# A change to a kernel

A Trainium2 kernel in raw Bass. Each change is traced through the code before it is run; then its result is given, and at the end why.

## The inputs

The reference program's inputs, by name, type and shape:

~~~text
L0_attn_x: float32 [8, 512, 256]
L0_attn_w_qkv: float32 [256, 768]
L0_attn_w_out: float32 [256, 256]
L0_attn_decay_param: float32 [16]
L0_ffn_router_w: float32 [32, 256]
L0_ffn_router_b: float32 [32]
L0_ffn_gate_w: float32 [32, 192, 256]
L0_ffn_up_w: float32 [32, 192, 256]
L0_ffn_down_w: float32 [32, 256, 192]
L0_ffn_shared_gate_w: float32 [192, 256]
L0_ffn_shared_up_w: float32 [192, 256]
L0_ffn_shared_down_w: float32 [256, 192]
~~~

## The kernel

This version passes the check below. Parts that the changes do not touch are left out, as marked.

~~~python
import concourse.bass as bass
from concourse import mybir
from contextlib import ExitStack
def moe_block(nc, x, w_qkv, w_out, decay_param, router_w, router_b, gate_w, up_w, down_w,
              shared_gate_w, shared_up_w, shared_down_w, w_late, out):
    f32, f16, i32, u32 = mybir.dt.float32, mybir.dt.float16, mybir.dt.int32, mybir.dt.uint32
    ALU = mybir.AluOpType
    ACT = mybir.ActivationFunctionType
    AX = mybir.AxisListType
    P = 128
    NB, S, H = x.shape
    T = NB * S
    NT = T // P
    TS = S // P
    HC = H // P
    HEADS = decay_param.shape[0]
    D = H // HEADS
    E, I, _ = gate_w.shape
    K = 4
# ... lines 20 to 22 left out
    GU = 2 * I
    GUW = HC * 2 * GU
    DNW = 4 * H
    EW = GUW + DNW
    NE = E + 1
    PREP = 3
    EARLY = PREP * NB
    ROUTED = T * K // P + E - 1
    TILES = NT + ROUTED
# ... lines 32 to 37 left out
    ROW = 2 * H + 32
    ID_AT, SHARE_AT, EXP_AT = 2 * H, 2 * H + 8, 2 * H + 16
# ... lines 40 to 42 left out
    with ctx:
# ... lines 44 to 47 left out
        def sem(name):
            return ctx.enter_context(nc.semaphore(name))
# ... lines 50 to 52 left out
        acc = [nc.dram_tensor(f"acc{n}_scratch", [T + P, H], f32, kind="Internal").ap() for n in range(ACCS)]
# ... lines 54 to 61 left out
        W = sb("W", [P, NE * EW], f16)
        LATE = (NE - EARLY) * EW // 2
        late = W[:, EARLY * EW:NE * EW].bitcast(f32)
        ARENA = 8448
        arena = sb("arena", [P, ARENA], f32)[:, :]
        def carver(region, size):
            at = [0]
            def carve(words):
                a = at[0]
                at[0] += words
                assert at[0] <= size, (at[0], size)
                return region[:, a:at[0]]
            return carve
        carve = carver(late, LATE)
        xnT = carve(HC * S).rearrange("p (c t) -> p c t", c=HC)
        wqkv_sb = carve(HC * 3 * H).rearrange("p (c n) -> p c n", c=HC)
        wout_sb = carve(HC * H).rearrange("p (c n) -> p c n", c=HC)
        kv = [carve(S) for _ in range(HC)]
        kphi = [carve(S) for _ in range(HC)]
        qks = [carve(S) for _ in range(HC)]
        qphi = [carve(S) for _ in range(HC)]
        ksum = [carve(S) for _ in range(HC)]
        kvsum = [carve(S) for _ in range(HC)]
        attn_words = carve(HC * S)
        attnT = attn_words.rearrange("p (c t) -> p c t", c=HC)
        rden_rows = attn_words.rearrange("p (j h) -> p j h", j=TS)
        xn = carve(TS * H).rearrange("p (j h) -> p j h", j=TS)
        blockones_at = carve(P)
        rden = carve(TS * HEADS)
        carve = carver(arena, ARENA)
        gu_nat = carve(PREP * 3 * H).rearrange("p (e m h) -> p e m h", e=PREP, m=3)
        dn_nat = carve(PREP * HC * (I + IC)).rearrange("p (e c i) -> p e c i", e=PREP, c=HC)
        row_words = carve(TS * H).rearrange("p (j h) -> p j h", j=TS)
        rows = row_words.bitcast(f16)
        x_sb = [carve(TS * H).rearrange("p (j h) -> p j h", j=TS) for _ in range(2)]
# ... lines 97 to 106 stand in the diff
        counts, tiles, tile_end = carve(E), carve(E), carve(E)
        at_end, step_up = carve(E), carve(E)
        ended = [carve(E) for _ in range(2)]
        half_word = carve(I)
        matched, share, token = carve(DEEP * K), carve(DEEP), carve(DEEP).bitcast(i32)
        STAGED = PREP * (3 * H + HC * (I + IC))
        carve = carver(arena[:, STAGED:], ARENA - STAGED)
        y_sb = [carve(H) for _ in range(ROUND)]
        xg_words = [carve(ROW // 2) for _ in range(XG)]
        xg = [words.bitcast(f16) for words in xg_words]
        xT = [carve(H).bitcast(f16).rearrange("p (s c t) -> p s c t", s=2, c=HC) for _ in range(2)]
        gate = carve(I)
        act32 = [carve(I) for _ in range(2)]
        halves = [words.bitcast(f16) for words in (half_word, carve(I))]
        aT = [carve(3 * P // 2).bitcast(f16).rearrange("p (n t) -> p n t", n=3) for _ in range(2)]
        sums = [[W[:, 2 * H * TS * (ACCS * b + n):2 * H * TS * (ACCS * b + n + 1)].bitcast(f32).rearrange("p (j h) -> p j h", j=TS)
# ... lines 123 to 136 left out
        before = sb("before", [P, P], f16)
# ... lines 138 to 144 left out
        picks = sb("picks", [P, TS * K * E], f16)
# ... lines 146 to 148 left out
        rank = sb("rank", [P, TS * K], f32)
        dest = sb("dest", [P, K * NT], i32)
# ... lines 151 to 153 left out
        payload = sb("payload", [P, TS * (ROW // 2 - H)], f32)[:, :].rearrange("p (j w) -> p j w", j=TS)
        ids = payload[:, :, 0:1].bitcast(i32)
        shares = payload[:, :, SHARE_AT // 2 - H:SHARE_AT // 2 - H + K]
        row_experts = payload[:, :, EXP_AT // 2 - H:EXP_AT // 2 - H + K]
# ... lines 158 to 175 left out
        psX = [psT[0][:, 0:H].bitcast(f16), psT[1][:, 0:H].bitcast(f16)]
# ... lines 177 to 179 left out
        psY = [psD[:, 0, 0:H], psD[:, 1, 0:H]]
# ... lines 181 to 217 left out
        top_done = sem("top_done")
        topi_done = sem("topi_done")
        prep_transposed = sem("prep_transposed")
        prep_hi = sem("prep_hi")
        prep_lo = sem("prep_lo")
        ids_made, route_made = sem("ids_made"), sem("route_made")
        share_shifted, share_exp, share_done = sem("share_shifted"), sem("share_exp"), sem("share_done")
        exps_done, picks_made, taken_done, seen_done = sem("exps_done"), sem("picks_made"), sem("taken_done"), sem("seen_done")
        rank_ready, picks_ranked, rank_done, dest_done = sem("rank_ready"), sem("picks_ranked"), sem("rank_done"), sem("dest_done")
        pay_stored = sem("pay_stored")
        list_loaded = [sem(f"list_loaded{n}") for n in range(LISTS)]
        rows_listed = [sem(f"rows_listed{n}") for n in range(LISTS)]
        dump_stored, zeros_made, zeros_stored = sem("dump_stored"), sem("zeros_made"), sem("zeros_stored")
# ... lines 231 to 237 stand in the diff
        y_stored = [sem(f"y_stored{c}") for c in range(ROUND)]
        x_turned, xT_done, share_picked, token_copied = sem("x_turned"), sem("xT_done"), sem("share_picked"), sem("token_copied")
        gu_ready, silu_done, a_done = sem("gu_ready"), sem("silu_done"), sem("a_done")
        a_hi_done, a_split = sem("a_hi_done"), sem("a_split")
        a_turned, aT_done = sem("a_turned"), sem("aT_done")
        y_ready, y_done = sem("y_ready"), sem("y_done")
        sums_loaded = [sem(f"sums_loaded{b}") for b in range(NB)]
        pairs_added, sums_added, out_stored = sem("pairs_added"), sem("sums_added"), sem("out_stored")
        block = ctx.enter_context(nc.Block())
        def shared_tile(t):
            return 0 <= t < NT
        def routed_tile(t):
            return NT <= t < TILES
        def a_tile(t):
# ... lines 252 to 260 stand in the diff
                return y_kept[t % ROUND], 16 * (t // ROUND + 1)
            return y_stored[t % ROUND], 16 * ((t - NT) // ROUND + 1)
        class Step:
            def __init__(self, b):
                self.b = b
                self.past, self.before, self.now, self.after = 2 <= b, 1 <= b <= NB, b < NB, b < NB - 1
        def steps(do):
            for b in range(NB + 1):
                do(Step(b))
        def wait_apart(eng, semaphore, value):
            eng.wait_ge(semaphore, value)
            nc.vector.memset(carrier[:, :], 0.0)
        SLOTS = [("prep", n) for n in range(6)] \
            + [("xn2", j) for j in range(TS)] + [("prep", n) for n in range(6, 9)]
        assert len(SLOTS) == 13
        ORDER = [("rank", 0)] + SLOTS
# ... lines 277 to 288 left out
        def wait_bank(eng, kind, n, st):
            at = ORDER.index((kind, n))
            for b in range(st.b, -1, -1):
                for other in reversed(ORDER[:at] if b == st.b else ORDER):
# ... lines 293 to 295 left out
        def load_experts(eng, b):
# ... lines 297 to 300 left out
                                 (shared_up_w[0:P - IC], gu_nat[IC:P, 0, 1]), (shared_up_w[P - IC:I], gu_nat[:, 0, 2]),
                                 (shared_down_w.rearrange("(c p) i -> p c i", p=P), dn_nat[:, 0, :, 0:I]),
                                 (shared_down_w[:, P:I].rearrange("(c p) i -> p c i", p=P), dn_nat[:, 0, :, I:I + IC])):
                    eng.dma_start(dst, src).then_inc(wstage_loaded, 16)
            e = PREP * b - 1 + q0
            which = slice(e, e + PREP - q0)
            for src, dst in ((gate_w[which, 0:P], gu_nat[:, q0:PREP, 0]), (gate_w[which, P:I], gu_nat[0:IC, q0:PREP, 1]),
                             (up_w[which, 0:P - IC], gu_nat[IC:P, q0:PREP, 1]), (up_w[which, P - IC:I], gu_nat[:, q0:PREP, 2])):
                eng.dma_start(dst, src.rearrange("e p h -> p e h")).then_inc(wstage_loaded, 16)
            for q in range(q0, PREP):
                down = down_w[e + q - q0]
                eng.dma_start(dn_nat[:, q, :, 0:I], down.rearrange("(c p) i -> p c i", p=P)).then_inc(wstage_loaded, 16)
                eng.dma_start(dn_nat[:, q, :, I:I + IC], down[:, P:I].rearrange("(c p) i -> p c i", p=P)).then_inc(wstage_loaded, 16)
# ... lines 314 to 321 stand in the diff
            row_at = [[sp.alloc_register(f"row_at{half}_{n}") for n in range(BATCH)] for half in range(2)]
            row_of = [0] * TILES
            def rows_of(batch):
# ... lines 325 to 334 stand in the diff
                    sp.wait_ge(x_turned, t - XG + 1)
                    if routed_tile(t - XG):
                        sp.wait_ge(share_picked, t - XG - NT + 1)
                if shared_tile(t):
                    sp.dma_start(xg_words[c][:, 0:H], xrow_tiles[t][:, 0:H]).then_inc(xg_loaded[c], 16)
                else:
                    if t == NT:
                        for j in range(NT - LISTS, NT):
                            sp.wait_ge(*listed(j))
                        sp.wait_ge(pads_listed, 16 * E)
                    if (t - NT) % BATCH == 0:
                        rows_of((t - NT) // BATCH)
                    sp.dma_start(xg_words[c], xlist[bass.ds(row_of[t], P)]).then_inc(xg_loaded[c], 16)
# ... lines 348 to 355 left out
            def store_payload(b):
                sp.wait_ge(ids_made, b + 1)
                sp.wait_ge(share_done, b + 1)
                sp.dma_start(xrow_v[b][:, :, H:ROW // 2], payload).then_inc(pay_stored, 16)
            FIRST = XG
            def load_list(j):
                if j >= LISTS:
                    sp.wait_ge(*listed(j - LISTS))
                if j == 0:
                    sp.wait_ge(pad_stored, 16)
                sp.wait_ge(xrow_stored, 16 * (j // TS + 1))
                sp.wait_ge(pay_stored, 16 * (j // TS + 1))
                sp.dma_start(list_row[j % LISTS][:, :], xrow_tiles[j]).then_inc(list_loaded[j % LISTS], 16)
# ... lines 369 to 380 stand in the diff
                    sp.wait_ge(x1_done, 2 * b)
                    sp.dma_start(x1_v[b - 1], x1_sb).then_inc(x1_stored, 16)
                    sp.wait_ge(split_done, 2 * b)
                    sp.dma_start(xrow_v[b - 1][:, :, 0:H], row_words).then_inc(xrow_stored, 16)
                if st.now:
                    if not st.before:
                        sp.wait_ge(setup_mm, 1)
                    sp.dma_start(x1_sb, xv[b]).then_inc(residual_loaded, 16)
                if b == 1:
                    sp.wait_ge(pads_made, 1)
                    sp.dma_start(pad_block, pad_row).then_inc(pad_stored, 16)
                    sp.wait_ge(pad_stored, 16)
# ... lines 393 to 404 stand in the diff
                if b == 0:
# ... lines 406 to 428 stand in the diff
                for n in range(ACCS):
                    sp.dma_start(sums[b][n], acc_v[n][b]).then_inc(sums_loaded[b], 16)
            for b in range(NB):
                sp.wait_ge(sums_added, b + 1)
                sp.dma_start(out_v[b], sums[b][0]).then_inc(out_stored, 16)
            sp.wait_ge(out_stored, 16 * NB)
        def w_halves(e, part):
# ... lines 436 to 448 stand in the diff
            nc.gpsimd.memset(row_words, 0.0).then_inc(zeros_made, 1)
            nc.gpsimd.memset(headsel, 0.0).then_inc(setup_pool, 1)
            nc.gpsimd.memset(ones_row, 1.0).then_inc(consts_made, 1)
            nc.gpsimd.memset(mhalf[:, :], -0.5).then_inc(consts_made, 1)
            nc.gpsimd.memset(eps[:, :], LN_EPS).then_inc(consts_made, 1)
            pool.wait_ge(setup_pool, 2)
            nc.gpsimd.affine_select(out=ident32[:, :], in_=ident32[:, :], compare_op=ALU.not_equal, fill=1.0,
                                    base=0, pattern=[[-1, P]], channel_multiplier=1).then_inc(consts_made, 1)
            hv = headsel.rearrange("p (h d) -> p h d", d=D)
            nc.gpsimd.affine_select(out=hv, in_=hv, compare_op=ALU.not_equal, fill=1.0,
                                    base=0, pattern=[[-1, HEADS], [0, D]], channel_multiplier=1).then_inc(consts_made, 1)
            pool.wait_ge(consts_made, 5)
            nc.gpsimd.tensor_copy(ident16[:, :], ident32[:, :]).then_inc(consts_made, 1)
# ... lines 462 to 473 left out
            nc.gpsimd.memset(pad_row, 0.0).then_inc(setup_pool, 1)
            pool.wait_ge(setup_pool, 6)
            nc.gpsimd.iota(pad_row[:, ID_AT // 2:ID_AT // 2 + 1].bitcast(i32), [[0, 1]], base=T, channel_multiplier=1).then_inc(pads_made, 1)
            def k_sum_product(b, c):
                pool.wait_ge(qphi_done, HC * b + c + 1)
                pool.wait_ge(ksum_done, HC * b + c + 1)
                nc.gpsimd.tensor_tensor(qks[c], qphi[c], ksum[c], ALU.mult).then_inc(qks_done, 1)
            def kv_sum_product(b, c):
                pool.wait_ge(kvsum_done, HC * b + c + 1)
                nc.gpsimd.tensor_tensor(kvsum[c], qphi[c], kvsum[c], ALU.mult).then_inc(qkv_done, 1)
            def root(n, b):
                pool.wait_ge(ln_aggr[n], TS * b + TS)
# ... lines 486 to 497 stand in the diff
                if b >= 1:
                    pool.wait_ge(pay_stored, 16 * b)
                nc.gpsimd.iota(ids, [[P, TS], [0, 1]], base=P * TS * b, channel_multiplier=1).then_inc(ids_made, 1)
# ... lines 501 to 537 stand in the diff
            for t in range(NT - ROUND, NT):
                pool.wait_ge(*y_sent(t))
            for t in range(NT, TILES):
                pool.wait_ge(token_copied, t - NT + 1)
                pool.wait_ge(y_done, t + 1)
                if t - ACCS >= NT:
                    pool.wait_ge(*y_sent(t - ACCS))
                nc.gpsimd.indirect_dma_start(acc[t % ACCS][:, :], bass.IndirectOffsetOnAxis(ap=token[:, (t - NT) % DEEP:(t - NT) % DEEP + 1], axis=0),
                                             y_sb[t % ROUND], None, compute_op=ALU.add).then_inc(y_stored[t % ROUND], 16)
        @block.scalar
        def _(act):
            act.dma_start(decay_in[:, :], decay_param.rearrange("(h o) -> h o", o=1)).then_inc(consts_loaded, 16)
            act.dma_start(rb_row, router_b.rearrange("(o e) -> o e", o=1)).then_inc(consts_loaded, 16)
# ... lines 551 to 553 left out
            nc.scalar.activation(decay[:, :], psT[0][:, 0:HC], ACT.Exp, scale=-1.0).then_inc(setup_act, 1)
            nc.scalar.activation(blockones, psT[1][:, 0:P], ACT.Copy).then_inc(setup_act, 1)
            nc.scalar.activation(rb[:, :], psV[:, 0:E], ACT.Copy).then_inc(setup_act, 1)
            nc.scalar.activation(rwT[:, :, 0, :], psD[:, 0, 0:HC * E].rearrange("p (c e) -> p c e", c=HC), ACT.Copy).then_inc(setup_act, 1)
            def act_tile(t):
                if t == 0:
                    share_out(NB - 1)
                if a_tile(t):
# ... lines 562 to 564 left out
                    nc.scalar.activation(gate, psG[t % 2][:, 0:I], ACT.Silu, scale=1 / WS).then_inc(silu_done, 1)
                if a_tile(t - 1):
                    u = (t - 1) % 2
                    act.wait_ge(a_turned, t)
                    nc.scalar.activation(aT[u].rearrange("p n t -> p (n t)"), psA[u], ACT.Copy).then_inc(aT_done, 1)
                if a_tile(t):
                    act.wait_ge(a_done, t + 1)
                    nc.scalar.activation(halves[t % 2][:, 0:I], act32[t % 2], ACT.Copy).then_inc(a_hi_done, 1)
                if a_tile(t - 2):
                    if t == 2:
                        act.wait_ge(xrow_stored, 16 * NB)
                    act.wait_ge(y_ready, t - 1)
                    if t - 2 >= ROUND:
                        act.wait_ge(*y_sent(t - 2 - ROUND))
                    if routed_tile(t - 2):
                        act.wait_ge(share_picked, t - 2 - NT + 1)
# ... lines 581 to 596 stand in the diff
            def xn_out(b):
                for c in range(HC):
                    act.wait_ge(xn_transposed, HC * b + c + 1)
                    nc.scalar.activation(xnT[:, c, :], psN[c][:, :], ACT.Copy).then_inc(xnT_ready, 1)
            def rows_hi(b, h):
                act.wait_ge(xn2_ready, TS * b + 2 * h + 2)
                nc.scalar.activation(rows[:, 2 * h:2 * h + 2, 0:H], xn2[:, 2 * h:2 * h + 2], ACT.Copy).then_inc(hi_done, 1)
            def prep_out(b, n):
                act.wait_ge(prep_transposed, 9 * b + n + 1)
                dst, _, width = w_halves(PREP * b + n // 3, n % 3)
                nc.scalar.activation(dst, bank_of("prep", n)[:, 0:width], ACT.Copy, scale=WS).then_inc(prep_hi, 1)
            def k_parts(b, c):
                act.wait_ge(k_ready, HC * b + c + 1)
                nc.scalar.activation(kv[c], psK[:, :], ACT.Exp)
                nc.scalar.activation(kphi[c], psK[:, :], ACT.Relu).then_inc(k_acted, 1)
            def q_parts(b, c):
                act.wait_ge(q_ready, HC * b + c + 1)
                nc.scalar.activation(qks[c], psQ[:, :], ACT.Exp)
                nc.scalar.activation(qphi[c], psQ[:, :], ACT.Relu).then_inc(q_acted, 1)
            def step(st):
                b = st.b
                if st.now:
                    k_parts(b, 0)
                if st.before:
                    act.wait_ge(den_inverted, b)
                    nc.scalar.activation(attn_words.rearrange("p (n d) -> p n d", d=D), rden[:, :].unsqueeze(2).to_broadcast([P, TS * HEADS, D]), ACT.Copy).then_inc(rden_spread, 1)
                if st.now:
# ... lines 624 to 629 stand in the diff
                    prep_out(b, 0)
                    q_parts(b, 1)
                    prep_out(b, 1)
                    prep_out(b, 2)
                if b + 2 < NB:
                    act.wait_ge(xn_ready, TS * (b + 1))
                    act.dma_start(x_sb[b % 2], xv[b + 2]).then_inc(x_loaded[b % 2], 16)
                if st.before:
                    if b == 1:
                        act.wait_ge(zeros_stored, 16 * (NB + 1))
                    else:
                        act.wait_ge(xrow_stored, 16 * (b - 1))
                    rows_hi(b - 1, 0)
# ... lines 643 to 651 left out
                if st.before:
                    for j in range(TS):
                        act.wait_ge(xn2_transposed, TS * (b - 1) + j + 1)
                        nc.scalar.activation(xT2[j % 2].rearrange("p s c t -> p (s c t)"),
                                             bank_of("xn2", j)[:, 0:H].bitcast(f16), ACT.Copy).then_inc(xT2_ready, 1)
# ... lines 657 to 664 left out
        def _(dve):
# ... lines 666 to 674 left out
            for j in range(TS):
                nc.vector.tensor_scalar(xn[:, j], x_sb[0][:, j], mv[0][:, j, 0:1], rstd[0][:, j:j + 1],
                                        ALU.subtract, ALU.mult).then_inc(xn_ready, 1)
            dve.wait_ge(setup_act, 4)
            nc.vector.tensor_scalar(decay[:, :], decay[:, :], 1.0, None, ALU.add).then_inc(setup_dve, 1)
            nc.vector.tensor_tensor(rwT[:, :, 1, :], psD[:, 0, 0:HC * E].rearrange("p (c e) -> p c e", c=HC),
                                    rwT[:, :, 0, :], ALU.subtract).then_inc(setup_dve, 1)
# ... lines 682 to 685 left out
            def norm(n, dst, src, b, done):
                dve.wait_ge(ln_rstd[n], b + 1)
                for j in range(TS):
                    nc.vector.tensor_scalar(dst[:, j], src[:, j], mv[n][:, j, 0:1], rstd[n][:, j:j + 1],
                                            ALU.subtract, ALU.mult).then_inc(done, 1)
            def phi(b, c):
# ... lines 692 to 697 left out
                nc.vector.tensor_tensor_scan(ksum[c], decay[:, c:c + 1].to_broadcast([P, S]), kphi[c], 0.0, ALU.mult, ALU.add).then_inc(ksum_done, 1)
            def k_times_v(b, c):
# ... lines 700 to 702 left out
                nc.vector.tensor_tensor(kv[c], psV[:, :], kphi[c], ALU.mult).then_inc(kv_done, 1)
            def kv_sum(b, c):
                dve.wait_ge(kv_done, HC * b + c + 1)
                nc.vector.tensor_tensor_scan(kvsum[c], decay[:, c:c + 1].to_broadcast([P, S]), kv[c], 0.0, ALU.mult, ALU.add).then_inc(kvsum_done, 1)
            def prep_out(b, n):
                dve.wait_ge(prep_hi, 9 * b + n + 1)
                hi, dst, width = w_halves(PREP * b + n // 3, n % 3)
                nc.vector.scalar_tensor_tensor(dst, bank_of("prep", n)[:, 0:width], WS, hi, ALU.mult, ALU.subtract).then_inc(prep_lo, 1)
            def step(st):
# ... lines 712 to 723 left out
                if st.before:
                    for c in range(HC):
# ... lines 726 to 728 left out
                        nc.vector.tensor_tensor(attnT[:, c, :], kvsum[c], psD[:, c, :], ALU.mult).then_inc(attn_done, 1)
# ... lines 730 to 734 left out
                if st.before:
                    for h in range(2):
# ... lines 737 to 739 left out
                        nc.vector.tensor_tensor(x1_sb[:, 2 * h:2 * h + 2], psD[:, h, :].rearrange("p (j h) -> p j h", h=H),
# ... lines 741 to 747 left out
                    dve.wait_ge(xn_transposed, HC * b + HC)
                    norm(0, xn, x_sb[(b + 1) % 2], b + 1, xn_ready)
                if st.now:
                    kv_sum(b, 0)
                if st.now:
                    for n in range(3):
                        prep_out(b, n)
                if st.before:
                    dve.wait_ge(x1_stored, 16 * b)
                    norm(1, xn2, x1_sb, b - 1, xn2_ready)
                if st.now:
                    for n in range(3, 6):
                        prep_out(b, n)
# ... lines 761 to 766 stand in the diff
                                            rb[:, :].unsqueeze(1).to_broadcast([P, TS, E]), ALU.add).then_inc(logits_done, 1)
                if st.now:
                    for n in range(6, 9):
                        prep_out(b, n)
                if st.before:
                    wait_apart(dve, logits_done, b + 1)
                    for j in range(TS):
                        nc.vector.max(top8[:, j], logits[:, j]).then_inc(top_done, 1)
                    wait_apart(dve, top_done, TS * b)
                    for j in range(TS):
                        nc.vector.max_index(idx8[:, j], top8[:, j], logits[:, j]).then_inc(topi_done, 1)
            links = [0]
            def link(instruction):
# ... lines 780 to 782 left out
            def choose(b):
# ... lines 784 to 786 left out
                v.tensor_tensor(shares, top8[:, :, 0:K], top8[:, :, 0:1].to_broadcast([P, TS, K]), ALU.subtract).then_inc(share_shifted, 1)
                dve.wait_ge(topi_done, TS * (b + 1))
                v.tensor_copy(row_experts, idx8[:, :, 0:K]).then_inc(exps_done, 1)
            def count_rows(b):
                v = nc.vector
                dve.wait_ge(exps_done, b + 1)
                v.tensor_tensor(picks_v, iota_e[:, :].unsqueeze(1).unsqueeze(1).to_broadcast([P, TS, K, E]),
                                row_experts.unsqueeze(3).to_broadcast([P, TS, K, E]), ALU.is_equal).then_inc(picks_made, 1)
# ... lines 795 to 800 left out
            picks_v = picks[:, :].rearrange("p (j k e) -> p j k e", j=TS, k=K)
            ranked = picks[:, :].bitcast(mybir.dt.int16)
            ranked_v = ranked.rearrange("p (j k e) -> p j k e", j=TS, k=K)
            def rank_picks(b):
                v = nc.vector
                dve.wait_ge(rank_ready, b + 1)
                v.tensor_tensor(ranked_v, picks_v, bank_of("rank", 0)[:, 0:TS * E].rearrange("p (j e) -> p j e", j=TS).unsqueeze(2).to_broadcast([P, TS, K, E]),
                                ALU.mult).then_inc(picks_ranked, 1)
                dve.wait_ge(picks_ranked, b + 1)
                v.tensor_reduce(rank[:, :], ranked.rearrange("p (n e) -> p n e", e=E), AX.X, ALU.add).then_inc(rank_done, 1)
            def place(b):
                v = nc.vector
                dve.wait_ge(rank_done, b + 1)
                v.scalar_tensor_tensor(dest[:, TS * K * b:TS * K * (b + 1)].rearrange("p (j k) -> p j k", k=K), row_experts, float(CAP), rank[:, :].rearrange("p (j k) -> p j k", k=K),
                                       ALU.mult, ALU.add).then_inc(dest_done, 1)
# ... lines 816 to 818 left out
                v.scalar_tensor_tensor(shares, shares, SCALE / WS, share_sum[:, :].unsqueeze(2).to_broadcast([P, TS, K]),
                                       ALU.mult, ALU.mult).then_inc(share_done, 1)
# ... lines 821 to 827 left out
            def end_tiles():
                v = nc.vector
                v.scalar_tensor_tensor(at_end[:, :], iota_e[:, :], float(CAP), counts[:, :], ALU.mult, ALU.add)
                link(v.tensor_copy(tiles[:, :], tiles_i[:, :]))
                link(v.tensor_tensor_scan(tile_end[:, :], one[:, :].to_broadcast([P, E]), tiles[:, :], 0.0, ALU.mult, ALU.add))
                link(v.scalar_tensor_tensor(at_end[:, :], tile_end[:, :], -float(P), at_end[:, :], ALU.mult, ALU.add))
                link(v.tensor_tensor(step_up[:, 0:E - 1], at_end[:, 1:E], at_end[:, 0:E - 1], ALU.subtract))
            def own_tiles(n):
                v = nc.vector
                link(v.tensor_scalar(ended[n][:, :], tile_end[:, :], row[:, n:n + 1], None, ALU.is_le, ALU.add, accum_out=owner[:, n:n + 1]))
                link(v.tensor_tensor(ended[n][:, 0:E - 1], ended[n][:, 0:E - 1], step_up[:, 0:E - 1], ALU.mult))
                link(v.tensor_reduce(first[:, n:n + 1], ended[n][:, 0:E - 1], AX.X, ALU.add))
            def place_tiles():
                v = nc.vector
                link(v.scalar_tensor_tensor(first[:, :], row[:, :], float(P), first[:, :], ALU.mult, ALU.add))
                link(v.tensor_scalar(first[:, :], first[:, :], at_end[:, 0:1], None, ALU.add))
                v.scalar_tensor_tensor(first_row[:, :], owner[:, :], float(E), first[:, :], ALU.is_lt, ALU.mult).then_inc(owner_done, 1)
            def tables_out():
# ... lines 846 to 848 left out
                v.tensor_scalar(owner_i[:, :], owner_all[0:1, :], float(E - 1), float(EW), ALU.min, ALU.mult).then_inc(tables_done, 1)
# ... lines 850 to 853 left out
            def share_pick(t):
                if routed_tile(t):
                    if t - NT >= DEEP:
                        dve.wait_ge(y_done, t - DEEP + 1)
                        dve.wait_ge(*y_sent(t - DEEP))
                    n = (t - NT) % DEEP
                    came = xg[t % XG]
                    nc.vector.tensor_copy(token[:, n:n + 1], came[:, ID_AT:ID_AT + 2].bitcast(i32)).then_inc(token_copied, 1)
                    nc.vector.scalar_tensor_tensor(matched[:, n * K:(n + 1) * K], came[:, EXP_AT:EXP_AT + 2 * K].bitcast(f32), owner_all[:, t - NT:t - NT + 1],
                                                   came[:, SHARE_AT:SHARE_AT + 2 * K].bitcast(f32), ALU.is_equal, ALU.mult,
                                                   accum_out=share[:, n:n + 1]).then_inc(share_picked, 1)
            def dve_tile(t):
# ... lines 866 to 873 left out
                if a_tile(t):
                    dve.wait_ge(silu_done, t + 1)
                    nc.vector.scalar_tensor_tensor(act32[t % 2], psG[t % 2][:, I:GU], 1 / WS, gate, ALU.mult, ALU.mult).then_inc(a_done, 1)
                if a_tile(t + 1):
                    share_pick(t + 1)
                if a_tile(t):
                    dve.wait_ge(a_hi_done, t + 1)
                    both = halves[t % 2]
                    nc.vector.tensor_tensor(both[:, I:2 * P], act32[t % 2][:, P:I], both[:, P:I], ALU.subtract).then_inc(a_split, 1)
                    nc.vector.tensor_tensor(both[:, 2 * P:3 * P], act32[t % 2][:, 0:P], both[:, 0:P], ALU.subtract).then_inc(a_split, 1)
                if t == 0:
                    rank_picks(NB - 1)
                    place(NB - 1)
                if t == 1:
                    count_tiles()
                if t == 2:
                    end_tiles()
                if t in (3, 4):
# ... lines 892 to 904 stand in the diff
                dve_tile(t)
            for b in range(NB):
                dve.wait_ge(sums_loaded[b], 16 * ACCS)
                nc.vector.tensor_tensor(sums[b][0], sums[b][0], sums[b][1], ALU.add).then_inc(pairs_added, 1)
                dve.wait_ge(pairs_added, b + 1)
                nc.vector.tensor_tensor(sums[b][0], sums[b][0], sums[b][2], ALU.add).then_inc(sums_added, 1)
        @block.tensor
        def _(pe):
            pe.wait_ge(consts_made, 6)
            pe.wait_ge(consts_loaded, 48)
            for c in range(HC):
                nc.tensor.matmul(psT[0][:, c:c + 1], headsel[:, c * P:(c + 1) * P], decay_in[:, :], start=True, stop=True)
            nc.tensor.matmul(psT[1][:, 0:P], headsel[:, 0:P], headsel[:, 0:P], start=True, stop=True)
# ... lines 918 to 929 left out
            def prep_in(st, n):
# ... lines 931 to 937 left out
                else:
                    for c in range(HC):
                        nc.tensor.transpose(bank[:, c * P:(c + 1) * P], dn_nat[:, q, c, 0:P], ident32[:, :])
                        last = nc.tensor.transpose(bank[:, H + c * P:H + (c + 1) * P],
                                                   dn_nat[:, q, c, P:I + IC], ident32[:, :])
                last.then_inc(prep_transposed, 1)
# ... lines 944 to 969 left out
                    last = nc.tensor.transpose(psX[t % 2][:, n * P:(n + 1) * P], xg[t % XG][:, n * P:(n + 1) * P], ident16[:, :])
                last.then_inc(x_turned, 1)
            expert_at = [[pe.alloc_register(f"expert_at{half}_{n}") for n in range(BATCH)] for half in range(2)]
            at_of = [0] * TILES
            def experts_of(batch):
                pe.load(expert_at[batch % 2], owner_i[0:1, BATCH * batch:BATCH * (batch + 1)])
                for n, r in enumerate(expert_at[batch % 2][0:ROUTED - BATCH * batch]):
                    at_of[NT + BATCH * batch + n] = pe.snap(r, min_val=0, max_val=(E - 1) * EW)
            def weights(t, off, width, height=P):
                if shared_tile(t):
                    return W[0:height, off:off + width]
                return W[0:height, bass.ds(at_of[t] + (EW + off), width)]
            def pe_tile(t):
# ... lines 983 to 989 stand in the diff
                    for sx, sw in ((0, 0), (0, 1), (1, 0)):
                        for h in range(HC):
                            last = nc.tensor.matmul(psG[t % 2][:, 0:GU], xT[t % 2][:, sx, h], weights(t, (2 * h + sw) * GU, GU),
                                                    start=(n == 0), stop=(n == 3 * HC - 1))
                            n += 1
                    last.then_inc(gu_ready, 1)
                if t + 4 >= NT and (t + 4 - NT) % BATCH == 0 and t + 4 < TILES:
                    experts_of((t + 4 - NT) // BATCH)
                if routed_tile(t):
                    for q in range(4):
                        pe.lower_ap(weights(t, GUW + q * H, H))
                if a_tile(t + 1):
# ... lines 1002 to 1019 left out
                if a_tile(t - 2):
# ... lines 1021 to 1023 left out
                    for n, (part, q, height) in enumerate(parts):
                        last = nc.tensor.matmul(psY[u], aT[u][0:height, part], weights(t - 2, GUW + q * H, H, height), start=(n == 0), stop=(n == len(parts) - 1))
                    last.then_inc(y_ready, 1)
                if routed_tile(t + 1):
                    for part in range(2 * HC):
                        pe.lower_ap(weights(t + 1, part * GU, GU))
            def hold_clock(n, bank=psV[:, :]):
                for _ in range(n):
                    nc.tensor.matmul(bank, ident16[:, :], W[:, 0:S], start=True, stop=True)
            def project(dst, st, c, which, acted, ready):
# ... lines 1034 to 1036 left out
                for h in range(HC):
                    last = nc.tensor.matmul(dst[:, :], wqkv_sb[:, h, which * H + c * P:which * H + (c + 1) * P], xnT[:, h, :],
                                            start=(h == 0), stop=(h == HC - 1))
                last.then_inc(ready, 1)
            def step(st):
# ... lines 1042 to 1067 left out
                if st.before:
                    pe.wait_ge(attn_done, HC * b)
                    for j in range(TS):
                        for c in range(HC):
                            last = nc.tensor.matmul(psD[:, j // 2, (j % 2) * H:(j % 2 + 1) * H], attnT[:, c, j * P:(j + 1) * P],
# ... lines 1073 to 1092 left out
                if st.before:
                    for j in range(TS):
# ... lines 1095 to 1097 left out
                        bank = bank_of("xn2", j)[:, 0:H].bitcast(f16)
                        for s in range(2):
                            for c in range(HC):
                                last = nc.tensor.transpose(bank[:, (s * HC + c) * P:(s * HC + c + 1) * P],
                                                           rows[:, j, s * H + c * P:s * H + (c + 1) * P], ident16[:, :])
# ... lines 1103 to 1144 left out
def kernel(**inputs):
# ... lines 1146 to 1150 left out
    given['w_late'] = laid_out(*[given[f'L0_ffn_{n}_w'][23:] for n in ('gate', 'up', 'down')])
    nc = _bacc.Bacc("TRN2", target_bir_lowering=False, num_devices=1)
    arrays, args = {}, []
    for name in _INS + ['w_late']:
# ... lines 1155 to 1164 left out
~~~

## The check

Each version is built for the chip and then run in the instruction-level simulator with its race detector on. The run must end, and the outputs must be finite and agree with the reference within bounds. A version can fail by a data race, a semaphore race, a deadlock, NaN or inf, wrong values, a read of memory that it has not written, or a refusal by the build. The simulator fills memory that was never written with NaN and refuses most reads of bytes that still belong to an earlier tile.

## Change 1, to the kernel above

~~~diff
--- before.py
+++ after.py
@@ -97,10 +97,11 @@
         x1_sb = carve(TS * H).rearrange("p (j h) -> p j h", j=TS)
         xn2 = x1_sb
         xT2 = [carve(H).bitcast(f16).rearrange("p (s c t) -> p s c t", s=2, c=HC) for _ in range(2)]
-        LW = GUW // 2 + DNW // 2
         carve = carver(arena, ARENA)
         STAGES = 2
-        stage = [carve(LW) for _ in range(STAGES)]
+        PART_AT = [0, GU, 2 * GU, 2 * GU + 2 * H]
+        PARTS = len(PART_AT) - 1
+        stage = [[carve(PART_AT[p + 1] - PART_AT[p]) for p in range(PARTS)] for _ in range(STAGES)]
         owner_all = carve(LISTED)
         owner_i = carve(LISTED)[0:1].bitcast(i32)
         row_i = carve(LISTED)[0:1].bitcast(i32)
@@ -231,7 +232,7 @@
         chain = sem("chain")
         counts_ready, counts_kept, pads_made, pad_stored, pads_listed = sem("counts_ready"), sem("counts_kept"), sem("pads_made"), sem("pad_stored"), sem("pads_listed")
         owner_done, owner_turned, tables_done = sem("owner_done"), sem("owner_turned"), sem("tables_done")
-        late_loaded = [sem(f"late_loaded{n}") for n in range(STAGES)]
+        late_loaded = [[sem(f"late_loaded{n}_{p}") for p in range(PARTS)] for n in range(STAGES)]
         late_hi, late_lo = sem("late_hi"), sem("late_lo")
         xg_loaded = [sem(f"xg_loaded{c}") for c in range(XG)]
         y_kept = [sem(f"y_kept{c}") for c in range(ROUND)]
@@ -252,9 +253,8 @@
             return 0 <= t < TILES
         def listed(j):
             return rows_listed[j % LISTS], 16 * K * (j // LISTS + 1)
-        def tiles_listed(b):
-            return range(3 * (b - 3), 3 * (b - 2)) if 3 <= b < NB else range(3 * (NB - 3), 3 * (NB - 3) + 5) if b == NB else range(0)
-        IN_WINDOW = tiles_listed(NB)[-1] + 1
+        LIST_FROM = [0, 0, 0] + [4 + 13 * n for n in range(NB - 2)] + [89]
+        FETCHED = [(LIST_FROM[b] + 7) // K for b in range(NB + 2)]
         PADDED = [E * max(b - 1, 0) // (NB - 2) for b in range(NB + 1)]
         def y_sent(t):
             if shared_tile(t):
@@ -314,8 +314,10 @@
         def staged(b):
             return 16 * (4 + 2 * PREP) * (b + 1) + 16 * 4
         LATE_N = NE - EARLY
-        def late_tile(t):
-            return (t - 5) // 3 if 5 <= t < 5 + 3 * LATE_N and (t - 5) % 3 == 0 else None
+        IN_LAST_PASS = STAGES * PARTS
+        def late_part(t):
+            k = t - 2 - (t - 2) // 4
+            return divmod(IN_LAST_PASS + k, PARTS) if 2 <= t and t % 4 != 1 and IN_LAST_PASS + k < PARTS * LATE_N else None
         WS = 256.0
         @block.sync
         def _(sp):
@@ -325,10 +327,10 @@
                 sp.load(row_at[batch % 2], row_i[0:1, BATCH * batch:BATCH * (batch + 1)])
                 for n, r in enumerate(row_at[batch % 2][0:ROUTED - BATCH * batch]):
                     row_of[NT + BATCH * batch + n] = sp.snap(r, min_val=0, max_val=E * CAP - P)
-            def load_late(n):
+            def load_late(n, p):
                 if n >= STAGES:
-                    sp.wait_ge(late_lo, n - STAGES + 1)
-                sp.dma_start(stage[n % STAGES], w_late[n]).then_inc(late_loaded[n % STAGES], 16)
+                    sp.wait_ge(late_lo, PARTS * (n - STAGES) + p + 1)
+                sp.dma_start(stage[n % STAGES][p], w_late[n][:, PART_AT[p]:PART_AT[p + 1]]).then_inc(late_loaded[n % STAGES][p], 16)
             def load_tile(t):
                 c = t % XG
                 if t >= XG:
@@ -369,12 +371,16 @@
             def step(st):
                 b = st.b
                 if b >= 3:
-                    for j in tiles_listed(b)[1:3]:
+                    for j in range(FETCHED[b], FETCHED[b] + 2):
                         load_list(j)
                 if b == NB:
                     sp.wait_ge(xn_ready, TS * NB)
                     for t in range(FIRST):
                         load_tile(t)
+                    sp.wait_ge(prep_transposed, 9 * NB)
+                    for n in range(STAGES):
+                        for p in range(PARTS):
+                            load_late(n, p)
                 if st.past:
                     store_payload(b - 2)
                 if st.before:
@@ -393,12 +399,9 @@
                 if 1 <= b < NB - 1:
                     for e in range(PADDED[b], PADDED[b + 1]):
                         sp.dma_start(xlist_e[e, 0:P], pad_block).then_inc(pads_listed, 16)
-                if b == 2:
-                    load_list(0)
-                if b >= 3:
-                    for j in tiles_listed(b)[3:]:
+                if b >= 2:
+                    for j in range(FETCHED[b] + 2 if b >= 3 else 0, FETCHED[b + 1]):
                         load_list(j)
-                    load_list(tiles_listed(b)[-1] + 1)
                 if st.after:
                     sp.wait_ge(prep_transposed, 9 * b + 9)
                     load_experts(sp, b + 1)
@@ -406,23 +409,23 @@
                     for n in range(2):
                         sp.dma_start(acc[n][T:T + P], x[0, 0:P]).then_inc(dump_stored, 16)
             steps(step)
-            sp.wait_ge(prep_transposed, 9 * NB)
             AHEAD = XG - 1
             for t in range(TILES + ROUND):
                 if AHEAD <= t + AHEAD < TILES and t + AHEAD >= FIRST:
                     load_tile(t + AHEAD)
                 if t < STAGES:
-                    load_late(t)
+                    for p in range(PARTS):
+                        load_late(STAGES + t, p)
                 if t == 9:
                     store_payload(NB - 1)
-                if t % 2 == 0 and IN_WINDOW + 1 + t // 2 < NT:
-                    load_list(IN_WINDOW + 1 + t // 2)
+                if t % 5 in (0, 2) and FETCHED[NB + 1] + t // 5 * 2 + t % 5 // 2 < NT:
+                    load_list(FETCHED[NB + 1] + t // 5 * 2 + t % 5 // 2)
                 if shared_tile(t - 3):
                     sp.wait_ge(y_done, t - 2)
                     sp.dma_start(acc1_tiles[t - 3], y_sb[(t - 3) % ROUND]).then_inc(y_kept[(t - 3) % ROUND], 16)
-                n = late_tile(t - 1)
-                if n is not None and n + STAGES < LATE_N:
-                    load_late(n + STAGES)
+                if late_part(t - 2) and late_part(t - 2)[0] + STAGES < LATE_N:
+                    n, p = late_part(t - 2)
+                    load_late(n + STAGES, p)
             for c in range(ROUND):
                 sp.wait_ge(*y_sent(TILES - ROUND + c))
             for b in range(NB):
@@ -436,13 +439,6 @@
             off = 2 * part * GU if part < HC else GUW
             width = GU if part < HC else 2 * H
             return W[:, e * EW + off:e * EW + off + width], W[:, e * EW + off + width:e * EW + off + 2 * width], width
-        def late_gu(n):
-            at = (EARLY + n) * EW
-            both = W[:, at:at + GUW].rearrange("p (h s n) -> p h s n", h=HC, s=2)
-            return both[:, :, 0], both[:, :, 1]
-        def late_dn(n):
-            at = (EARLY + n) * EW + GUW
-            return W[:, at:at + DNW // 2], W[:, at + DNW // 2:at + DNW]
         @block.gpsimd
         def _(pool):
             nc.gpsimd.memset(ident32[:, :], 0.0).then_inc(setup_pool, 1)
@@ -486,12 +482,12 @@
                 nc.gpsimd.tensor_tensor(vare[n][:, :], mv[n][:, :, 1], eps[:, :], ALU.add).then_inc(ln_vare[n], 1)
                 pool.wait_ge(ln_vare[n], b + 1)
                 nc.gpsimd.tensor_tensor(rstd[n][:, :], vare[n][:, :], mhalf[:, :], ALU.pow).then_inc(ln_rstd[n], 1)
-            def list_rows(j, which=range(K)):
-                for k in which:
-                    if k == 0:
+            def list_rows(a, z):
+                for n in range(a, z):
+                    j = n // K
+                    if n % K == 0:
                         pool.wait_ge(list_loaded[j % LISTS], 16 * (j // LISTS + 1))
                         pool.wait_ge(dest_done, j // TS + 1)
-                    n = K * j + k
                     nc.gpsimd.indirect_dma_start(xlist[:, :], bass.IndirectOffsetOnAxis(ap=dest[:, n:n + 1], axis=0),
                                                  list_row[j % LISTS][:, :], None).then_inc(rows_listed[j % LISTS], 16)
             def number_rows(b):
@@ -501,37 +497,41 @@
             def step(st):
                 b = st.b
                 def list_some(a, z):
-                    for n in range(a, min(z, K * len(tiles_listed(b)))):
-                        list_rows(tiles_listed(b)[n // K], [n % K])
+                    if b >= 2:
+                        list_rows(min(LIST_FROM[b] + a, LIST_FROM[b + 1]), min(LIST_FROM[b] + z, LIST_FROM[b + 1]))
                 if st.past:
                     number_rows(b - 2)
-                list_some(0, 3)
+                if b >= 3:
+                    list_some(0, 3)
                 if st.after:
                     root(0, b + 1)
-                list_some(3, 6)
+                if b >= 3:
+                    list_some(3, 6)
                 if st.now:
                     k_sum_product(b, 0)
-                list_some(6, 8)
+                if b >= 3:
+                    list_some(6, 8)
                 if st.before:
                     root(1, b - 1)
                 if st.now:
                     kv_sum_product(b, 0)
-                list_some(8, 9)
+                if b >= 3:
+                    list_some(8, 9)
                 if st.before:
                     for h in range(2):
                         part = slice(2 * h, 2 * h + 2)
                         pool.wait_ge(hi_done, 2 * (b - 1) + h + 1)
                         nc.gpsimd.tensor_tensor(rows[:, part, H:2 * H], xn2[:, part], rows[:, part, 0:H], ALU.subtract).then_inc(split_done, 1)
-                list_some(9, 12)
+                if b >= 3:
+                    list_some(9, 12)
                 if st.now:
                     k_sum_product(b, 1)
                     kv_sum_product(b, 1)
-                list_some(12, 20)
+                list_some(12 if b >= 3 else 0, 20)
             root(0, 0)
             steps(step)
             number_rows(NB - 1)
-            for j in range(IN_WINDOW, NT):
-                list_rows(j)
+            list_rows(LIST_FROM[NB + 1], K * NT)
             pool.wait_ge(x1_stored, 16 * NB)
             pool.wait_ge(dump_stored, 16 * 2)
             pool.wait_ge(zeros_stored, 16 * (NB + 1))
@@ -581,16 +581,15 @@
                         nc.scalar.activation(y_sb[(t - 2) % ROUND], psY[t % 2], ACT.Copy, scale=share[:, (t - 2 - NT) % DEEP:(t - 2 - NT) % DEEP + 1]).then_inc(y_done, 1)
                     else:
                         nc.scalar.activation(y_sb[(t - 2) % ROUND], psY[t % 2], ACT.Copy, scale=1 / WS).then_inc(y_done, 1)
-                n = late_tile(t)
-                if n is not None:
-                    act.wait_ge(late_loaded[n % STAGES], 16 * (n // STAGES + 1))
-                    if n == 0:
+                if late_part(t):
+                    if t == 2:
                         act.wait_ge(proj_ready, 2 * NB)
                         act.wait_ge(attn_done, HC * NB)
-                    hi, _ = late_gu(n)
-                    nc.scalar.activation(hi, stage[n % STAGES][:, 0:GUW // 2].rearrange("p (h n) -> p h n", h=HC), ACT.Copy, scale=WS).then_inc(late_hi, 1)
-                    hi, _ = late_dn(n)
-                    nc.scalar.activation(hi, stage[n % STAGES][:, GUW // 2:LW], ACT.Copy, scale=WS).then_inc(late_hi, 1)
+                    late_high(*late_part(t))
+            def late_high(n, p):
+                act.wait_ge(late_loaded[n % STAGES][p], 16 * (n // STAGES + 1))
+                hi, _, _ = w_halves(EARLY + n, p)
+                nc.scalar.activation(hi, stage[n % STAGES][p], ACT.Copy, scale=WS).then_inc(late_hi, 1)
             def share_out(b):
                 act.wait_ge(share_shifted, b + 1)
                 nc.scalar.activation(shares, shares, ACT.Exp).then_inc(share_exp, 1)
@@ -624,6 +623,10 @@
                     q_parts(b, 0)
                 if st.past:
                     share_out(b - 2)
+                if b == NB:
+                    for n in range(STAGES):
+                        for p in range(PARTS):
+                            late_high(n, p)
                 if st.now:
                     k_parts(b, 1)
                 if st.now:
@@ -761,6 +764,10 @@
                     phi(b, 1)
                     k_times_v(b, 1)
                     kv_sum(b, 1)
+                if b == NB:
+                    for n in range(STAGES):
+                        for p in range(PARTS):
+                            late_low(n, p)
                 if st.before:
                     dve.wait_ge(logits_ready, TS * b)
                     nc.vector.tensor_tensor(logits[:, :, :], psD[:, 0, 0:TS * E].rearrange("p (j e) -> p j e", e=E),
@@ -892,13 +899,12 @@
                     own_tiles(t - 3)
                 if t == 5:
                     place_tiles()
-                n = late_tile(t)
-                if n is not None:
-                    dve.wait_ge(late_hi, 2 * n + 2)
-                    hi, lo = late_gu(n)
-                    nc.vector.scalar_tensor_tensor(lo, stage[n % STAGES][:, 0:GUW // 2].rearrange("p (h n) -> p h n", h=HC), WS, hi, ALU.mult, ALU.subtract)
-                    hi, lo = late_dn(n)
-                    nc.vector.scalar_tensor_tensor(lo, stage[n % STAGES][:, GUW // 2:LW], WS, hi, ALU.mult, ALU.subtract).then_inc(late_lo, 1)
+                if late_part(t - 1):
+                    late_low(*late_part(t - 1))
+            def late_low(n, p):
+                dve.wait_ge(late_hi, PARTS * n + p + 1)
+                hi, lo, _ = w_halves(EARLY + n, p)
+                nc.vector.scalar_tensor_tensor(lo, stage[n % STAGES][p], WS, hi, ALU.mult, ALU.subtract).then_inc(late_lo, 1)
             dve.wait_ge(route_made, 7)
             steps(step)
             for t in range(TILES + 1):
@@ -983,7 +989,7 @@
                 if t == 0:
                     turn_in(0)
                 if t == NT:
-                    pe.wait_ge(late_lo, LATE_N)
+                    pe.wait_ge(late_lo, PARTS * LATE_N)
                 if a_tile(t):
                     pe.wait_ge(xT_done, t + 1)
                     n = 0
~~~

### Trace

1. The diff, in order.
- `stage`: two slots of three parts, cut by PART_AT, instead of two whole words of LW.
- `late_loaded`: six semaphores instead of two.
- `LIST_FROM` and `FETCHED` replace `tiles_listed` and `IN_WINDOW`.
- `late_part` replaces `late_tile`.
- sync: `load_late(n, p)`; the first six loads and the wait on `prep_transposed` move into step NB; new list loads; new tail pacing.
- `late_gu` and `late_dn` go; `w_halves` serves instead.
- gpsimd: `list_rows(a, z)` over single scatters, starting in step 2.
- scalar: `late_high`, also in step NB. vector: `late_low`, also in step NB. tensor: waits for `PARTS * LATE_N`.

2. Sizes. `w_late` starts at routed expert 23, so EARLY is 24 and NB is 8. The head shapes give H=256, HC=2, I=192, GU=384, GUW=1536, DNW=1024, EW=2560, TS=4, NT=32. With E=32, NE is 33 and LATE_N is 9. That E is inferred; W then takes 33*2560*2 = 168960 bytes a partition and fits.

3. Part layout. PART_AT is [0, 384, 768, 1280], widths 384, 384 and 512, sum 1280 = old LW. The arena offsets after `stage` do not move. `w_halves(e, p)` gives offsets 0, 768 and 1536 with lo at +width. The old view `(h s n)` put hi of h at h*768 and lo at +384, and down at 1536 and 2048. The bytes are the same, and the operands are plain SBUF slices legal on both engines.

4. `late_part`. t=2,3,4 give k=0,1,2, thus (2,0),(2,1),(2,2). t=5 is skipped. t=6 gives k=3, (3,0). t=10 gives k=6, (4,0). The last is k=20 at t=28, (8,2). Step NB covers (0,0) to (1,2), so 27 parts run once each in order. The tuple is truthy even with a zero part, and None elsewhere. PE waits for 27 at t=32, and `late_low` of (8,2) is in dve tile 29, which needs nothing of PE tile 32.

5. Are stage slots overwritten while read? Load (n,p) waits `late_lo >= 3*(n-2)+p+1`, exactly the increment of (n-2,p). That DVE instruction waited for `late_hi >= 3*(n-2)+p+1`, so both readers finished. (2,0) to (3,2) load at sync t=0,1 with waits 1 to 6, all met by step NB. Then `late_part(t-2)` loads (4,0) at t=4, for ACT at t=10; (8,0) at t=20, for ACT at t=26. Each `late_loaded[n%2][p]` has one DMA in flight and the wait is the full 16*(n//2+1). The Trainium skill's DMA page warns about two flights sharing one semaphore; here there are never two.

6. Do the early stage loads hit the expert staging? stage takes arena words 0..2559, over gu_nat (0..2303) and part of dn_nat. The removed wait `prep_transposed, 9 * NB` reappears directly ahead of the loads, so every transpose has read them. `load_tile` writes at or beyond STAGED=3840, so it stays clear.

7. Do late slots 0 and 1 hit live attention data? `late` words: xnT 0..1023, wqkv_sb 1024..2559, wout_sb 2560..3071, kv from 3072. Slot n takes 1280n..1280n+1279, so slots 0 and 1 cover exactly xnT and wqkv_sb. Their reader is `project` on PE, last in step 7. ACT waits `late_loaded`, issued only after `prep_transposed >= 72`, the last transpose of step 7's last slot. PE matmuls complete in order, as the Trainium skill's TensorE page states. Did the V projection of c=1 go before that slot? PE's order there is left out, but the DVE runs `k_times_v(b, 1)` before `prep_out(b, 6..8)`, and ACT additionally waits `den_inverted` for batch 7. The printed lines support the order.

8. Slot 2 onward holds wout_sb, kv and the rest. `if t == 2` waits `proj_ready, 2 * NB` and `attn_done, HC * NB` before (2,0), which is the old guard moved with its first use. DVE is ordered behind by late_hi.

9. Deadlock in step 8? Sync waits for PE step 7, whose suppliers' step 7 work needs only sync's step 7. Act's `late_high` waits sync loads and `share_out(6)`; `share_shifted` comes from DVE `choose(6)`, whose call is in a left-out part of the DVE step, all of which lies before `late_low`. DVE's earlier `x1_stored` wait is met by sync after its loads, which do not need DVE's late work. No cycle.

10. Lists. LIST_FROM = 0,0,0,4,17,30,43,56,69,89. FETCHED = 1,1,1,2,6,9,12,15,19,24. Sync loads 0,1 in step 2; 2,3 then 4,5 in step 3; 6,7 then 8; 9,10 then 11; 12,13 then 14; 15,16 then 17,18; 19,20 then 21,22,23. The tail: t=0,2,5,7,10,12,15,17 gives 24..31. Each tile is loaded once.

11. Are the loads' sources there? Tile 8 in step 4 needs `pay_stored` 48; store_payload(2) precedes it. Tile 16 at the start of step 7 needs 80, stored in step 6. Tile 20 at the start of step 8 needs 96, stored in step 7. Tile 28 at t=10 needs 128, and store_payload(7) is at t=9.

12. Scatter coverage: segments 0,3,6,8,9,12,20 meet end to end, clipped by LIST_FROM[b+1]. Step 2 does n=0..3, last on the queue; step 3 does 4..16; step 8 does 69..88; the tail does 89..127. n=89 skips its waits because n=88, same tile 22, made them. Tile 0 in step 2 needs `dest_done` 1; `store_payload(0)` in step 2 already needs share_done from the same batch, so `place(0)` is there. Tile 4 (n=16) needs 2, place(1) in step 3. Tile 22 needs 6, place(5) in step 7.

13. LISTS is left out. With 4, load 5 needs listed(1), finished by n=7 in the second group of step 3; load 18 needs n=59 in step 7; load 23 needs n=79, in the 9..12 group of step 8, while its tiles 19 and 20 were loaded earlier. With 3, load 23 needs n=83, and tile 21 (n=84) loads before that wait. Neither locks.

14. Pads: `xlist_e[e, 0:P]` stores already ran beside scatters in steps 3 to 6; `first` computed back from each expert's end suggests rows lie beyond the pads. The exact rank offset is left out, and starting one step earlier keeps the same address sets.

15. Weighing: no fault found. The riskiest new access is ACT writing late slots 0 and 1 over xnT and wqkv_sb in step 8, closed by `sp.wait_ge(prep_transposed, 9 * NB)` ahead of the loads that `late_high` waits for. The remaining doubt is the unseen PE and DVE order and LISTS. The forecast is a pass.

Verdict before the run: it passes the check (chance of passing: 85 in 100).

### Result

The version passed the check. It also gave the right result on a Trainium2 chip.

## Why change 1 passed

A near version deadlocked:

~~~text
DeadlockException: Deadlock detected!
simulate(): machine quiescent with 54 timeline(s) still parked — deadlock:
  core 0 I-10967: parked on SemWait { wait: SyncWait { sync_type: semaphore, id: 221, ant_name: Some("a_split"), wait_mode: sem_ge_imm, wait_value: Some(26), wait_reg: None }, receive_overhead_ns: 29 }
  core 0 I-10987
~~~

From that version to this one:

~~~diff
--- before.py
+++ after.py
@@ -419,6 +419,6 @@
                 if t == 9:
                     store_payload(NB - 1)
-                if t % 2 == 0 and FETCHED[NB + 1] + t // 2 < NT:
-                    load_list(FETCHED[NB + 1] + t // 2)
+                if t % 5 in (0, 2) and FETCHED[NB + 1] + t // 5 * 2 + t % 5 // 2 < NT:
+                    load_list(FETCHED[NB + 1] + t // 5 * 2 + t % 5 // 2)
                 if shared_tile(t - 3):
                     sp.wait_ge(y_done, t - 2)
~~~

The fragile place is the sync queue's tail. `load_list(j)` waits `pay_stored, 16 * (j // TS + 1)`, and the only source of the eighth payload, `store_payload(NB - 1)`, is issued by the same queue at `t == 9`. With FETCHED[9] = 24, tile 28 needs 128, while seven earlier stores give 112.

The near version's `FETCHED[NB + 1] + t // 2` asks for tile 28 at t=8. Sync then parks on a value that only its own later instruction can supply. The passing line, `t % 5 in (0, 2)` with `t // 5 * 2 + t % 5 // 2`, loads 24, 25, 26, 27 at t=0, 2, 5, 7 and reaches 28 at t=10. The kernel before the change also used t // 2, but from 21, so tile 28 came at t=14.

The message names a wait for `a_split` at 26, which is tile 12 at two increments a tile. That is likely a downstream victim of the stopped sync queue. The printed part of the message does not show sync's own wait. The rule comes from the code: an in-order queue must issue the producer before it waits on it.

The early writes over `xnT` and `wqkv_sb` follow `sp.wait_ge(prep_transposed, 9 * NB)` and ACT's `den_inverted` wait. No run removes those.

The trace in hindsight. The forecast was right. Step 11 decided it: tile 28 is loaded at t=10 and needs 128, "and store_payload(7) is at t=9". Step 10's tail list recounts correctly. The trace named step 7 as the riskiest access; the run shows the tighter margin was step 11's, one trip wide. Step 7 partly leans on left-out PE order: DVE's order of `k_times_v` and `prep_out` does not by itself order PE's matmuls. E in step 2, the call sites in steps 9 and 12, LISTS in step 13 and the rank offset in step 14 were inferred. The pass settles those doubts for this program's run.

To carry over. When loads on an in-order queue are moved earlier or started from a higher index, compute for each tile the trip that issues it and the semaphore value it needs, and check that the same queue has already issued the store that supplies that value.
